# A change to a kernel

A Trainium2 kernel in raw Bass. Each change is traced through the code before it is run; then its result is given, and at the end why.

## The inputs

From the reference program:

~~~python
kernel_name = 'mk_gps_d1_gnn_r8_e88e23'
~~~

The reference program's inputs, by name, type and shape:

~~~text
x: float32 [6250, 256]
src: int32 [100000]
dst: int32 [100000]
L0_gnn_W1: float32 [256, 256]
L0_gnn_att_src1: float32 [4, 64]
L0_gnn_att_dst1: float32 [4, 64]
L0_gnn_b1: float32 [256]
L0_gnn_W2: float32 [256, 256]
L0_gnn_att_src2: float32 [4, 64]
L0_gnn_att_dst2: float32 [4, 64]
L0_gnn_b2: float32 [256]
L0_mix_Wqkv: float32 [1536, 256]
L0_mix_Wout: float32 [256, 512]
L0_mix_bout: float32 [256]
L0_ffn_gate_w: float32 [256, 16]
L0_ffn_gate_b: float32 [16]
L0_ffn_w1: float32 [16, 256, 512]
L0_ffn_b1: float32 [16, 512]
L0_ffn_w2: float32 [16, 512, 256]
L0_ffn_b2: float32 [16, 256]
L0_ffn_gamma: float32 [256]
L0_ffn_beta: float32 [256]
~~~

## The kernel

This version passes the check below. Parts that the changes do not touch are left out, as marked.

~~~python
from contextlib import ExitStack
import numpy as np
import concourse.bass as bass
from concourse import mybir
F32 = mybir.dt.float32
BF16 = mybir.dt.bfloat16
I32 = mybir.dt.int32
I16 = mybir.dt.int16
U32 = mybir.dt.uint32
ALU = mybir.AluOpType
ACT = mybir.ActivationFunctionType
AX = mybir.AxisListType
ds = bass.ds
# ... lines 14 to 16 left out
C = 256
H = 4
# ... lines 19 to 21 left out
KT = 8
CE = KT * P
SLOTS = 3
# ... lines 25 to 37 left out
NX = 16
FF = 512
A2 = 2 * N
XT = (A2 + NX * (P - 1)) // P
assert (E - FULL * CE) % KT == 0 and REST < P
def hold(eng, sem, value, tick):
    eng.wait_ge(sem, value)
    eng.sem_inc(tick, 1)
class Chain:
# ... lines 47 to 52 left out
    def hold(self, ins, tick):
        self.n += 1
        ins.then_inc(self.sem, 1)
        hold(self.eng, self.sem, self.base + self.n, tick)
# ... lines 57 to 60 left out
def skewed(eng, n, period, head, tail, stages):
# ... lines 62 to 64 left out
    def whole(t):
        for o, step in stages:
            if 0 <= t - o < n:
                step(t - o, (t - o) % period, (t - o) // period)
    for t in range(min(least, 0), start):
        whole(t)
    if turns:
        with eng.Fori(0, turns) as m:
            for r in range(period):
                for o, step in stages:
                    k = start + r - o
                    step(m * period + k, k % period, m + k // period)
# ... lines 77 to 79 left out
def tiles(eng, *stages):
    def told(step):
        return lambda i, q, u: step(i, q)
    skewed(eng, NT, BUFS, BUFS, 1, [(o, told(step)) for o, step in stages])
# ... lines 84 to 86 left out
    return not isinstance(i, int) or i >= n
def build(nc, a, out):
    dram = {}
    def scratch(name, shape, dt=F32):
        dram[name] = nc.dram_tensor(name, shape, dt, kind="Internal").ap()
        return dram[name]
    srcp = scratch("srcp", (NC * CE,), I32)
    codes_d = scratch("codes_d", (NC * CE,), I16)
    xnT_d = scratch("xnT_d", (NT, P, C))
    table = [scratch("table0", (NT * P, GW)), scratch("table1", (NT * P, GW))]
    xf_d = scratch("xf_d", ((NT + 1) * P, GW))
# ... lines 98 to 104 stand in the diff
        def stage(program, *args):
            own = []
            def sem(name):
                own.append(nc.alloc_semaphore(name=name))
                return own[-1]
            program(nc, *args, sem)
            nc.clear_and_free_semaphores(own)
            nc.all_engine_barrier()
        ident = sb("ident", [P, P])
        ones = sb("ones", [P, P])
        eps = sb("eps", [P, 1])
# ... lines 116 to 118 left out
        landed = sb("landed", [1, 2, XT], I32)
# ... lines 120 to 122 left out
        acc = sb("acc", [P, NT + 3, GW])
        extra = acc[:, NT, 0:4 * (NT + 1)].rearrange("p (t c) -> p t c", c=4)
        with ExitStack() as gnn:
            identb = sb("identb", [P, P], BF16, gnn)
            iota = sb("iota", [P, P], BF16, gnn)
            mixM = sb("mixM", [P, 2, C], F32, gnn)
# ... lines 129 to 131 left out
            vs = [w1[:, 11 + b, 0] for b in range(SLOTS)]
            xnT = [w1[:, 4 + b, 0, 0:C] for b in range(SLOTS)]
            wq, woutT, zmix = (w1[:, e].rearrange("p a (b f) -> p (a b) f", f=C) for e in (8, 9, 10))
            attention = (xnT_d, eps, wkvT, wq, woutT, zmix, sq, ks, vs, xnT, dotsT, mixM)
# ... lines 136 to 145 left out
            own = sb("own", [P, NT + 2, H], F32, gnn)
# ... lines 147 to 150 left out
            edges = (codes_d, partition, iota, acc, own, peak, parts, windows)
            attention_weights = (wkvT, wq, woutT, wext1)
            spare = w1[:, 14:16].rearrange("p e k f -> p (e k f)")
            ahead = w1[:, 12:16].rearrange("p e k f -> p (e k f)")
            hidden = (a, table[1], ident, dtab, wext1, spare)
            combine = (a, xnT_d, xf_d, moe_d, ident, ones, eps, mixM, hot, extra, w1, weights_in, ahead)
# ... lines 157 to 161 left out
            with ExitStack() as edge:
                idx = sb("idx", [P, SLOTS, KT], I32, edge)
                G = sb("gathered", [P, SLOTS, KT, GW], F32, edge)
                stage(bounds, 0, ident, ones, acc, dtab, own, peak, parts, wide, srcp, table[0], idx, G, firsts[0])
                stage(maxima, 0, srcp, table[0], ident, identb, iota, own, peak, parts, wide, windows)
                stage(gat_edges, 0, srcp, table[0], idx, G, firsts[0], *edges, attention, hidden)
                stage(bounds, 1, ident, ones, acc, dtab, own, peak, parts, wide, srcp, table[1], idx, G, firsts[1])
                stage(maxima, 1, srcp, table[1], ident, identb, iota, own, peak, parts, wide, windows)
                stage(gat_edges, 1, srcp, table[1], idx, G, firsts[1], *edges, None, combine)
        with ExitStack() as ffn:
            w2 = sb("w2", [P, NX, FF // P, C], F32, ffn)
            b1T = sb("b1T", [P, NX, FF // P], F32, ffn)
            stage(order, a, xf_d, ident, ones, hot, extra, token, expert_f, expert, landed, acc, w1, w1e, w2, b1T, weights_in)
            stage(experts, a, xf_d, moe_d, spare_d, ident, expert, expert_f, token, landed, w1, w1e, w2, b1T, acc, weights_in)
        stage(finish, a, moe_d, out, eps, ident, acc)
    nc.clear_and_free_semaphores([weights_in, *firsts[0], *firsts[1]])
def prepare(nc, a, srcp, codes_d, partition, ident, identb, ones, iota, eps, code, lower, upper, first_tile, passes,
            acc, dtab, dotsT, wext, attention_weights, sem):
    with ExitStack() as ctx:
# ... lines 181 to 244 left out
        def _(dve):
# ... lines 246 to 259 left out
            attention_columns(dve, weights, wext, att, attw)
# ... lines 261 to 325 left out
        def _(act):
            act.dma_start(wext[:, :, 0:C], a["L0_gnn_W1"].rearrange("(k p) n -> p k n", p=P)).then_inc(s["w_loaded"], 16)
# ... lines 328 to 354 left out
def project_inputs(nc, a, xnT_d, table, ident, eps, acc, dtab, wext, sem):
    with ExitStack() as ctx:
# ... lines 357 to 368 left out
        s = {n: sem("i_" + n) for n in ("x_in0", "x_in1", "x_in2", "x_in3", "xT_out0", "xT_out1", "xT_out2", "xT_out3", "xT_ps", "xT", "h_ps", "h_out",
                                        "h_stored", "stats", "root", "xn", "first", "norm", "tick")}
# ... lines 371 to 387 left out
        def _(dve):
            first, norm = Chain(dve, s["first"]), Chain(dve, s["norm"])
            def stats(i, q):
                first.at(i)
                dve.wait_ge(s[f"x_in{q}"], (i - q) * 16 // BUFS + 16)
                first.hold(dve.bn_stats(st[:, q % 2, :], x[:, q, :]), s["tick"])
# ... lines 394 to 403 left out
        def _(act):
            def project(i, q):
# ... lines 406 to 419 left out
            tiles(act, (0, root), (1, turned), (1, store_x), (2, project))
# ... lines 421 to 423 left out
        def _(pe):
            def project(i, q):
# ... lines 426 to 428 left out
                for kc in range(2):
                    ins = pe.matmul(psH[:, q % 2, 0:HW], xnT[:, q, kc, :], wext[:, kc, :], start=(kc == 0), stop=(kc == 1))
# ... lines 431 to 438 left out
            tiles(pe, (1, turn), (2, project))
def attention_columns(dve, chain, wext, att, attw):
    for j in range(2):
        for kc in range(2):
            chain.link(dve.tensor_tensor(attw[:, kc, :], wext[:, kc, 0:C], att[:, j, :], ALU.mult))
            chain.link(dve.tensor_reduce(wext[:, kc, C + j * H:C + (j + 1) * H], attw[:, kc, :].rearrange("p (h c) -> p h c", h=H), AX.X, ALU.add))
# ... lines 445 to 450 left out
def bounds(nc, layer, ident, ones, acc, dtab, own, peak, parts, wide, srcp, table, idx, G, ahead, sem):
    with ExitStack() as ctx:
# ... lines 453 to 459 left out
        spread = sb("bd_spread", [P, H])
        most = sb("bd_most", [P, 1])
        rest = sb("bd_rest", [P, NT + 2, H])
        ps = ctx.enter_context(nc.psum_tensor(f"bd_ps{layer}", [P, 512], F32))
        s = {n: sem(f"bd{layer}_{n}") for n in ("steps", "ends", "turned", "diagonal", "spread")}
        block = ctx.enter_context(nc.Block())
        @block.sync
        def _(sp):
            sp.dma_start(idx[:, 0, :], srcp[0:CE].rearrange("(p t) -> p t", t=KT)).then_inc(ahead[0], 16)
        @block.gpsimd
        def _(pool):
# ... lines 471 to 477 stand in the diff
            full = acc[:, 0:NT - 1, C:GW].rearrange("p i h -> p h i")
            chain.link(dve.tensor_reduce(low[:], full, AX.X, ALU.min))
            chain.link(dve.tensor_reduce(ends[:, 0:H], full, AX.X, ALU.max))
            chain.link(dve.tensor_tensor(low[0:LAST, :], low[0:LAST, :], acc[0:LAST, NT - 1, C:GW], ALU.min))
            chain.link(dve.tensor_tensor(ends[0:LAST, 0:H], ends[0:LAST, 0:H], acc[0:LAST, NT - 1, C:GW], ALU.max))
            dve.tensor_scalar(ends[:, H:2 * H], low[:], -1.0, None, ALU.mult).then_inc(s["ends"], 1)
            dve.wait_ge(s["turned"], 1)
            chain.link(dve.tensor_reduce(head[:], ps[0:2 * H, 0:P], AX.X, ALU.max))
            dve.tensor_scalar(diag[:], ident[0:2 * H, 0:2 * H], head[:, 0:1], None, ALU.mult).then_inc(s["diagonal"], 1)
            chain.link(dve.tensor_tensor(own[:], acc[:, 0:NT + 2, C:GW], dtab[:, 0:NT + 2, :], ALU.add))
            dve.scalar_tensor_tensor(own[:], own[:], SLOPE, own[:], ALU.mult, ALU.max)
# ... lines 489 to 507 left out
def maxima(nc, layer, srcp, table, ident, identb, iota, own, peak, parts, wide, windows, sem):
    with ExitStack() as ctx:
# ... lines 510 to 514 left out
        idx = sb("mx_idx", [P, KT], I32)
        dwin = sb("mx_dwin", [P, 6 * H], BF16)
# ... lines 517 to 521 left out
        hotT = sb("mx_hotT", [P, KT, P], BF16)
# ... lines 523 to 533 left out
        s = {n: sem(f"m{layer}_{n}") for n in ("idx_in", "dwin", "g_in", "pass", "hot", "turned", "hotT", "targets", "placed", "placedT",
                                               "read", "steps", "ends", "tick")}
        block = ctx.enter_context(nc.Block())
        def passes_over(eng, begin, step, end=None):
            rounds = eng.value_load(passes[0:1, 0:1], min_val=1, max_val=NT + 1)
            with eng.Fori(0, rounds) as r:
                begin(r)
                with eng.Fori(0, NC) as c:
                    step(r * NC + c, c)
# ... lines 543 to 547 left out
        def _(sp):
            def step(g, c):
                sp.wait_ge(s["read"], g + 1)
                sp.dma_start(idx[:], srcp[ds(c * CE, CE)].rearrange("(p t) -> p t", t=KT)).then_inc(s["idx_in"], 16)
            with far(sp):
                passes_over(sp, lambda r: None, step)
        @block.gpsimd
        def _(pool):
            def step(g, c):
                hold(pool, s["idx_in"], g * 16 + 16, s["tick"])
                for k in range(KT):
                    pool.indirect_dma_start(out=G[:, k, :], out_offset=None, in_=table,
                                            in_offset=bass.IndirectOffsetOnAxis(ap=idx[:, k:k + 1], axis=0)).then_inc(s["g_in"], 16)
            with far(pool):
                passes_over(pool, lambda r: None, step)
        @block.vector
        def _(dve):
            chain = Chain(dve, s["steps"])
            STEPS = 10
            def step(g, c):
                chain.at(g * STEPS)
                tile = dve.value_load(window_tile[0:1, ds(c, 1)], min_val=0, max_val=NT)
                for k in range(KT):
                    dve.tensor_scalar(hot[:, k, :], iota[:], code_r[:, ds(c * KT + k, 1)], None, ALU.is_equal).then_inc(s["hot"], 1)
                blend(dve, chain, dwin[:], half[:], parts, tile, lower[:, ds(c, 1)], upper[:, ds(c, 1)]).then_inc(s["dwin"], 1)
                dve.wait_ge(s["hot"], g * KT + KT)
                chain.link(dve.tensor_scalar(away[:], hot[:], BIG, -BIG, ALU.mult, ALU.add))
                dve.wait_ge(s["targets"], g + 1)
                chain.link(dve.tensor_reduce(target[:], psD[:].rearrange("p (k g) c h -> p k g h c", g=2)[:, :, 0, :, :], AX.X, ALU.add))
                dve.wait_ge(s["g_in"], g * 16 * KT + 16 * KT)
                ins = dve.tensor_tensor(z[:], target[:], G[:, :, C:GW], ALU.add)
                chain.link(ins)
                dve.sem_inc(s["read"], 1)
                chain.link(dve.scalar_tensor_tensor(z[:], z[:], SLOPE, z[:], ALU.mult, ALU.max))
                for k in range(KT):
                    for h in range(H):
                        dve.scalar_tensor_tensor(placed[:, h, :], hot[:, k, :], z[:, k, h:h + 1], away[:, k, :], ALU.mult, ALU.add).then_inc(s["placed"], 1)
                    dve.wait_ge(s["placedT"], g * KT + k + 1)
                    ins = dve.tensor_reduce(found[:, k, :], psV[:], AX.X, ALU.max)
                    if k == KT - 1:
                        chain.link(ins)
                    else:
                        ins.then_inc(s["tick"], 1)
                chain.link(dve.tensor_reduce(best[:], found[:].rearrange("p k h -> p h k"), AX.X, ALU.max))
                chain.link(dve.tensor_scalar(mine[:, 0, :], best[:], lower[:, ds(c, 1)], far_lo[:, ds(c, 1)], ALU.mult, ALU.add))
                chain.link(dve.tensor_scalar(mine[:, 1, :], best[:], upper[:, ds(c, 1)], far_hi[:, ds(c, 1)], ALU.mult, ALU.add))
                chain.link(dve.tensor_tensor(peak[:, ds(tile, 2), :], peak[:, ds(tile, 2), :], mine[:], ALU.max))
                assert chain.n == STEPS
            def end(r):
                dve.tensor_scalar(code_r[:], code_r[:], -SPREAD, None, ALU.add).then_inc(s["pass"], 1)
                dve.tensor_scalar(window_tile[:], window_tile[:], 1, NT, ALU.add, ALU.min).then_inc(s["pass"], 1)
                hold(dve, s["pass"], r * 2 + 7, s["tick"])
            with far(dve):
                dve.tensor_copy(code_r[:], code[:]).then_inc(s["pass"], 1)
                dve.tensor_copy(window_tile[:], first_tile[:]).then_inc(s["pass"], 1)
                dve.tensor_copy(peak[:], own[:]).then_inc(s["pass"], 1)
                dve.tensor_scalar(far_lo[:], upper[:], -BIG, None, ALU.mult).then_inc(s["pass"], 1)
                dve.tensor_scalar(far_hi[:], lower[:], -BIG, None, ALU.mult).then_inc(s["pass"], 1)
                dve.sem_inc(s["read"], 1)
                hold(dve, s["pass"], 5, s["tick"])
                passes_over(dve, lambda r: None, step, end)
# ... lines 609 to 611 left out
        def _(act):
            def step(g, c):
                act.wait_ge(s["turned"], g + 1)
                act.activation(hotT[:], psT[:], ACT.Copy).then_inc(s["hotT"], 1)
            with far(act):
                passes_over(act, lambda r: None, step)
        @block.tensor
        def _(pe):
            def step(g, c):
                pe.wait_ge(s["hot"], g * KT + KT)
                for k in range(KT):
                    ins = pe.transpose(psT[:, k, :], hot[:, k, :], identb[:])
                ins.then_inc(s["turned"], 1)
                pe.wait_ge(s["hotT"], g + 1)
                pe.wait_ge(s["dwin"], g + 1)
                for k in range(KT):
                    ins = pe.matmul(psD[:, 2 * k:2 * k + 2, :, :].rearrange("p g c h -> p (g c h)"), hotT[:, k, :], dwin[:], start=True, stop=True)
                ins.then_inc(s["targets"], 1)
                for k in range(KT):
                    pe.wait_ge(s["placed"], (g * KT + k) * H + H)
                    for h in range(H):
                        ins = pe.transpose(psV[:, h, :], placed[:, h, :], ident[:])
                    ins.then_inc(s["placedT"], 1)
            with far(pe):
                passes_over(pe, lambda r: None, step)
def gat_edges(nc, layer, srcp, table, idx, G, ahead, codes_d, partition, iota, acc, own, peak, parts, windows, attention, last, sem):
    with ExitStack() as ctx:
# ... lines 639 to 643 left out
        dwin = sb("dwin", [P, SLOTS, 6 * H], BF16)
        half = sb("half", [P, SLOTS, 6 * H], BF16)
        codes = sb("codes", [P, 2, CE], I16)
        mark = sb("mark", [P, 1])
        hotf = sb("hotf", [P, SLOTS, KT, P])
        hotT = sb("hotT", [P, 2, KT, P], BF16)
# ... lines 650 to 656 left out
        psA = pb("psA_e", [P, SLOTS, 512])
        if attention:
            xnT_d, eps, wkvT, wq, woutT, zmix, sq, ks, vs, xnT, dotsT, mixM = attention
            a, table_out, ident, dtab, wext, scratch = last
# ... lines 661 to 669 left out
        else:
            a, xnT_d, xf_d, moe_d, ident, ones, eps, mixM, pair_hot, extra, w1, weights_in, scratch = last
# ... lines 672 to 679 left out
                return scratch[:, taken[0] - n:taken[0]]
            x = [part(C) for b in range(SLOTS)]
            xnT = [part(C) for b in range(SLOTS)]
            hidden, xf, xfT, beta, gate = part(C), part(C), part(C), part(C), part(2 * NX).rearrange("p (k e) -> p k e", k=2)
            bias = part(2 * C)
            gbias = part(NX)
            logits = part(NT * NX).rearrange("p (t e) -> p t e", e=NX)
            st, mv, rs = part(6), part(2), part(3)
            masked = hotf[:].rearrange("p q k f -> p (q k f)")[:, 0:NT * NX].rearrange("p (t e) -> p t e", e=NX)
            number_i = sb("number_i", [P, NX], I32)
            number = sb("number", [P, NX])
            top = sb("top", [P, NT, 2])
# ... lines 692 to 698 stand in the diff
            names += ["xn_in0", "xn_in1", "xn_in2", "keys_ps", "values_ps", "squared", "kvsum", "kvroot", "ks", "vs", "dots", "key",
                      "relu", "projected", "out", "stored"]
        else:
# ... lines 702 to 708 stand in the diff
        PER_STORE = 16 if attention else 32
        def chunks(eng, begin, end, *stages):
            rounds = eng.value_load(passes[0:1, 0:1], min_val=1, max_val=NT + 1)
            with eng.Fori(0, rounds) as r:
                def told(step):
                    return lambda c, k, u: step(r * NC + c, c, k % SLOTS, k % 2, r * len(range(k % SLOTS, NC, SLOTS)) + u * 2 + k // SLOTS)
                def tile_of(step):
                    def even(c, k, u):
                        if k % 2 == 0:
                            b = k // 2
                            step(r * NT + (u * SLOTS + b), u * SLOTS + b, b, r * len(range(b, NT, SLOTS)) + u)
                    return even
                begin(r)
                skewed(eng, NC, 2 * SLOTS, 2, 2, [(o, tile_of(step) if by_tile else told(step)) for o, step, *by_tile in stages])
                end(r)
            return rounds
        def nothing(r):
            pass
        def new_pass(eng):
            return lambda r: hold(eng, s["pass"], r * 3 + 3, s["tick"])
        def new_dest(eng):
            return lambda r: hold(eng, s["dests"], r + 1, s["tick"])
# ... lines 731 to 738 left out
        def _(sp):
            def next_load(r):
                hold(sp, s["logits"], r * NC + NC + SLOTS, s["tick"])
                sp.dma_start(idx[:, 0, :], srcp[0:CE].rearrange("(p t) -> p t", t=KT)).then_inc(s["idx_in0"], 16)
            def load(g, c, q, par, use):
                if isinstance(c, int) and c == 0:
                    return
                hold(sp, s["logits"], g + 1, s["tick"])
                sp.dma_start(idx[:, q, :], srcp[ds(c * CE, CE)].rearrange("(p t) -> p t", t=KT)).then_inc(s[f"idx_in{q}"], 16)
            def load_codes(g, c, q, par, use):
                hold(sp, s["hotT"], g + 1, s["tick"])
                sp.dma_start(codes[:, par, :], codes_d[ds(c * CE, CE)].rearrange("(o e) -> o e", o=1).to_broadcast([P, CE])).then_inc(s[f"codes_in{par}"], 16)
            sp.sem_inc(s["stored"], PER_STORE)
            if attention:
# ... lines 753 to 758 left out
                rounds = chunks(sp, new_pass(sp), next_load, (0, load), (-1, load_codes), (1, load_x, True))
            else:
# ... lines 761 to 764 left out
                for rows in (xf_d, moe_d):
                    sp.dma_start(rows[NT * P:(NT + 1) * P, 0:C], mixM[:, 0, :]).then_inc(s["constants"], 16)
                sp.dma_start(gbias, a["L0_ffn_gate_b"].rearrange("(o e) -> o e", o=1).to_broadcast([P, NX])).then_inc(s["constants"], 16)
                def load_x(t, i, b, use):
                    n = rows_of(i)
                    sp.wait_ge(s["mixed"], t + 1)
                    sp.dma_start(x[b][0:n, :], a["x"][ds(i * P, n), :]).then_inc(s[f"x_in{b}"], 16)
                    sp.dma_start(xnT[b], xnT_d[ds(i, 1), :, :].rearrange("o p f -> (o p) f")).then_inc(s[f"x_in{b}"], 16)
                rounds = chunks(sp, new_pass(sp), next_load, (0, load), (-1, load_codes), (6, load_x, True))
            hold(sp, s["stored"], rounds * (PER_STORE * NT) + PER_STORE, s["tick"])
        @block.gpsimd
        def _(pool):
            steps = Chain(pool, s["dest_steps"])
            def dests():
                pool.tensor_scalar(dest[:], iota[0:1, 0:NT], behind[:, 0:1], float(NT + 2), ALU.add, ALU.min).then_inc(s["dests"], 1)
# ... lines 780 to 786 stand in the diff
                pool.wait_ge(s[f"idx_in{q}"], 16 * use + 16)
                hold(pool, s["added"], g + 1, s["tick"])
                gather_rows(q)
            def next_dests(r):
                hold(pool, s["idx_in0"], r * (16 * FIRST) + 16 * FIRST + 16, s["tick"])
                hold(pool, s["added"], r * NC + NC + SLOTS, s["tick"])
                gather_rows(0)
                hold(pool, s["stored"], r * (PER_STORE * NT) + PER_STORE * (NT + 1), s["tick"])
                pool.tensor_scalar(behind[:], behind[:], -SPREAD, None, ALU.add).then_inc(s["dest_steps"], 1)
                hold(pool, s["dest_steps"], r + 2, s["tick"])
                dests()
            if not attention:
                pool.iota(number_i[:], pattern=[[1, NX]], base=0, channel_multiplier=0).then_inc(s["number"], 1)
# ... lines 800 to 806 stand in the diff
            dve.sem_inc(s["target_read"], 1)
            dve.sem_inc(s["acc"], 2 * SLOTS)
            dve.sem_inc(s["hotT"], 2)
            dve.tensor_copy(mark[:], partition[:]).then_inc(s["pass"], 1)
            dve.tensor_copy(code_r[:], code[:]).then_inc(s["pass"], 1)
            dve.tensor_copy(window_tile[:], first_tile[:]).then_inc(s["pass"], 1)
            dve.tensor_tensor(own[:], own[:], peak[:], ALU.subtract).then_inc(s["own"], 1)
            dve.wait_ge(s["own_weights"], 1)
            for h in range(H):
                f = acc[:, 0:NT, h * CH:(h + 1) * CH]
                dve.tensor_tensor(f, f, acc[:, 0:NT, C + h:C + h + 1].to_broadcast([P, NT, CH]), ALU.mult).then_inc(s["own_terms"], 1)
            dve.wait_ge(s["own_terms"], H)
            chain, nears = Chain(dve, s["vsteps"]), Chain(dve, s["nears"])
            nears.link(dve.tensor_scalar(closing[:], passes[:], -SPREAD, NT + 2 * SPREAD, ALU.mult, ALU.add))
            STEPS = 1
            logit = Chain(dve, s["logit_steps"])
            target, maximum = (both[:].rearrange("p (k g) h -> p k g h", g=2)[:, :, g, :] for g in range(2))
            def one_hot(g, c, q, par, use):
                dve.wait_ge(s[f"codes_in{par}"], g * 8 - par * 8 + 16)
                dve.tensor_scalar(hotT[:, par, :, :].rearrange("p k f -> p (k f)"), codes[:, par, :], mark[:, 0:1], None, ALU.is_equal).then_inc(s["hotT"], 1)
                tile = dve.value_load(window_tile[0:1, ds(c, 1)], min_val=0, max_val=NT)
                chain.at(g * STEPS)
                blend(dve, chain, dwin[:, q, :], half[:, q, :], parts, tile, lower[:, ds(c, 1)], upper[:, ds(c, 1)]).then_inc(s["dwin"], 1)
            def edge_logits(g, c, q, par, use):
                logit.at(g * 2)
# ... lines 832 to 838 stand in the diff
            def placed(g, c, q, par, use):
                dve.wait_ge(s["added"], g + 1)
                dve.tensor_tensor(hotf[:, q, :, :], iota[:].rearrange("p (k f) -> p k f", k=1).to_broadcast([P, KT, P]),
                                  code_r[:, ds(c * KT, KT)].rearrange("p (k f) -> p k f", f=1).to_broadcast([P, KT, P]), ALU.is_equal).then_inc(s["hotf"], 1)
            def edge_scale(g, c, q, par, use):
                dve.wait_ge(s["weights"], g * 2 + 2)
                f = G[:, q, :, 0:C].rearrange("p k (h c) -> p k h c", h=H)
                w = psW[:, 0:KT * H].rearrange("p (k h c) -> p k h c", k=KT, c=1).to_broadcast([P, KT, H, CH])
                dve.tensor_tensor(f, f, w, ALU.mult).then_inc(s["scaled"], 1)
            def gain(g, c, q, par, use):
                first = dve.value_load(window_tile[0:1, ds(c, 1)], min_val=0, max_val=NT)
                dve.wait_ge(s["added"], g + 1 + SLOTS)
                for half_of, mask in enumerate((lower, upper)):
                    dve.wait_ge(s["acc"], g * 2 + 2 * SLOTS)
                    into = acc[:, ds(first + half_of, 1), :].rearrange("p o f -> p (o f)")
                    dve.scalar_tensor_tensor(into, psA[:, q, 0:GW], mask[:, ds(c, 1)], into, ALU.mult, ALU.add).then_inc(s["acc"], 1)
            def denominators(t, i, b, use):
                dve.wait_ge(s["hidden"], t + 1)
                if attention:
                    dve.wait_ge(s["out"], t * 2 + 2)
                hold(dve, s["acc"], t * 4 + (4 if isinstance(i, int) and i == NT - 1 else 6) + 2 * SLOTS, s["tick"])
                d = dest_of(dve, i)
                dve.reciprocal(rden[:], acc[:, ds(d, 1), C:GW].rearrange("p o h -> p (o h)")).then_inc(s["rden"], 1)
            def next_pass(r):
                dve.wait_ge(s["acc"], r * (2 * NC) + 2 * NC + 2 * SLOTS)
                dve.tensor_scalar(code_r[:], code_r[:], -SPREAD, None, ALU.add).then_inc(s["pass"], 1)
                dve.tensor_scalar(mark[:], mark[:], float(P), None, ALU.add).then_inc(s["pass"], 1)
# ... lines 866 to 869 left out
                dve.sem_inc(s["pass"], 1)
            if attention:
# ... lines 872 to 874 left out
                def keys(t, i, b, use):
# ... lines 876 to 879 left out
                    dve.wait_ge(s["dots"], t + SLOTS)
# ... lines 881 to 885 left out
                rounds = chunks(dve, both_new(dve), next_pass, (1, edge_logits), (1, placed), (1, edge_scale), (6, keys, True), (-1, one_hot), (3, gain), (5, denominators, True), (5, sums, True))
                hold(dve, s["dots"], rounds * NT + SLOTS, s["tick"])
# ... lines 888 to 894 left out
                dve.tensor_copy(mixM[:].rearrange("p k f -> p (k f)"), psM[:, 0:2 * C])
            else:
                steps = Chain(dve, s["end"])
                def stats(t, i, b, use):
                    hold(dve, s["mixed"], t + 1 + SLOTS, s["tick"])
                    dve.bn_stats(st, psY[:, 0:C]).then_inc(s["halves"], 1)
                    hold(dve, s["halves"], t + 1, s["tick"])
# ... lines 902 to 916 left out
                rounds = chunks(dve, both_new(dve), next_pass, (1, edge_logits), (1, placed), (8, scales, True), (1, edge_scale), (-1, one_hot), (3, gain), (5, denominators, True), (7, stats, True), (7, with_beta, True))
                hold(dve, s["gate_logits"], rounds * NT + 1, s["tick"])
                steps.link(dve.tensor_tensor(logits, logits, gbias.rearrange("p (t e) -> p t e", t=1).to_broadcast([P, NT, NX]), ALU.add))
                wide = number[:].rearrange("p (t e) -> p t e", t=1).to_broadcast([P, NT, NX])
                for k in range(2):
                    l = masked if k else logits
# ... lines 923 to 928 left out
                    if k == 0:
                        steps.link(dve.scalar_tensor_tensor(masked, h, -3e38, logits, ALU.mult, ALU.add))
# ... lines 931 to 940 left out
        def _(act):
            act.sem_inc(s["hidden"], 1)
            act.wait_ge(s["own"], 1)
            act.activation(acc[:, 0:NT, C:GW], own[:, 0:NT, :], ACT.Exp).then_inc(s["own_weights"], 1)
            def exps(g, c, q, par, use):
                act.wait_ge(s["logits"], g + 1 + SLOTS)
                act.activation(G[:, q, :, C:GW], t[:], ACT.Exp).then_inc(s["weights"], 1)
                act.activation(psW[:, 0:KT * H].rearrange("p (k h) -> p k h", h=H), t[:], ACT.Exp).then_inc(s["weights"], 1)
            def divide(t, i, b, use):
                d = dest_of(act, i)
                act.wait_ge(s["rden"], t + 1)
                if not attention:
                    act.wait_ge(s["yb"], t + 1)
                act.wait_ge(s["fin_turned" if attention else "mixed"], t + (1 if attention else SLOTS))
# ... lines 955 to 957 left out
            if attention:
                def squares(t, i, b, use):
                    act.wait_ge(s["keys_ps"], t + 1 + SLOTS)
                    act.wait_ge(s["values_ps"], t + 1 + SLOTS)
                    act.wait_ge(s["kvsum"], t + 1)
                    act.activation(sq, psKV[:], ACT.Square).then_inc(s["squared"], 1)
                    act.wait_ge(s["dots"], t + 1)
# ... lines 965 to 988 left out
                chunks(act, new_dest(act), nothing, (9, store, True), (6, roots, True), (1, exps), (6, divide, True), (5, squares, True), (7, relu, True), (8, copies, True))
            else:
                act.wait_ge(s["codes_in1"], 16)
                act.wait_ge(s["idx_in2"], 16)
# ... lines 993 to 1006 left out
                def gates(t, i, b, use):
                    act.wait_ge(s["gated"], t + 2)
                    act.activation(logits[:, ds(i, 1), :].rearrange("p o f -> p (o f)"), psG[:, 0:NX], ACT.Copy).then_inc(s["gate_logits"], 1)
# ... lines 1010 to 1016 left out
                chunks(act, new_dest(act), nothing, (9, store, True), (8, root, True), (1, exps), (13, gates, True), (11, xf_turned, True), (6, divide, True), (8, normalise, True))
                act.wait_ge(s["gap"], 1)
                act.activation(gap[:], gap[:], ACT.Exp).then_inc(s["exp"], 1)
        @block.tensor
        def _(pe):
            pe.sem_inc(s["added"], SLOTS)
            pe.sem_inc(s["fin_turned"], 1)
            def targets(g, c, q, par, use):
                pe.wait_ge(s["dwin"], g + 1)
                pe.wait_ge(s["hotT"], g + 3)
                pe.wait_ge(s["target_read"], g + 1)
                if attention and later(c, 1):
                    pe.wait_ge(s["scaled"], g)
# ... lines 1030 to 1035 stand in the diff
                pe.wait_ge(s["acc"], g * 2 + 2)
                for k in range(KT):
                    ins = pe.matmul(psA[:, q, 0:GW], hotf[:, q, k, :], G[:, q, k, :], start=(k == 0), stop=(k == KT - 1))
                ins.then_inc(s["added"], 1)
            if attention:
                def values(t, i, b, use):
                    pe.wait_ge(s[f"xn_in{b}"], 16 * use + 16)
                    pe.wait_ge(s["vs"], t + 1)
                    for kc in range(2):
                        ins = pe.matmul(psKV[:, 1, :], xnT[b][:, kc * P:(kc + 1) * P], wkvT[:, kc, 1, :], start=(kc == 0), stop=(kc == 1))
                    ins.then_inc(s["values_ps"], 1)
                def keys(t, i, b, use):
# ... lines 1048 to 1051 left out
                def dots(t, i, b, use):
# ... lines 1053 to 1058 left out
                    ins.then_inc(s["dots"], 1)
                def fin_turn(t, i, b, use):
                    pe.wait_ge(s["hidden"], t + 2)
                    pe.wait_ge(s["out"], t * 2 + 4)
                    for kc in range(2):
                        ins = pe.transpose(psF[:, kc * P:(kc + 1) * P], hidden[:, kc * P:(kc + 1) * P], ident[:])
                    ins.then_inc(s["fin_turned"], 1)
                def project(t, i, b, use):
                    pe.wait_ge(s["relu"], t + 1)
                    for kc in range(2):
                        ins = pe.matmul(psF[:, 0:HW], hidT[:, kc, :], wext[:, kc, :], start=(kc == 0), stop=(kc == 1))
                    ins.then_inc(s["projected"], 1)
                pe.sem_inc(s["dots"], SLOTS)
# ... lines 1072 to 1078 stand in the diff
                ins.then_inc(s["end"], 1)
                pe.wait_ge(s["end"], 10)
                for kc in range(2):
                    for hp in range(4):
                        ins = pe.matmul(psM[:, kc * C:(kc + 1) * C], wq[:, hp, kc * P:(kc + 1) * P], zmix[:, hp, :], start=(hp == 0), stop=(hp == 3))
                ins.then_inc(s["end"], 1)
            else:
                def mix(t, i, b, use):
                    pe.wait_ge(s[f"x_in{b}"], 32 * use + 32)
                    pe.wait_ge(s["hidden"], t + 2)
                    pe.wait_ge(s["xf"], t + 1)
                    for kc in range(2):
                        pe.matmul(psY[:, 0:C], xnT[b][:, kc * P:(kc + 1) * P], mixM[:, kc, :], start=(kc == 0), stop=False)
# ... lines 1092 to 1094 left out
                def fin_turn(t, i, b, use):
                    pe.wait_ge(s["xf"], t + 2)
                    pe.wait_ge(s["xfT"], t + 1)
                    for kc in range(2):
                        ins = pe.transpose(psX[:, kc * P:(kc + 1) * P], xf[:, kc * P:(kc + 1) * P], ident[:])
                    ins.then_inc(s["fin_turned"], 1)
                def gates(t, i, b, use):
                    pe.wait_ge(s["xfT"], t + 2)
                    pe.wait_ge(s["gate_logits"], t + 1)
                    for kc in range(2):
                        ins = pe.matmul(psG[:, 0:NX], xfT[:, kc * P:(kc + 1) * P], gate[:, kc, :], start=(kc == 0), stop=(kc == 1))
                    ins.then_inc(s["gated"], 1)
                pe.sem_inc(s["mixed"], SLOTS)
# ... lines 1108 to 1114 stand in the diff
            return ctx.enter_context(nc.sbuf_tensor(name, shape, dt))
        GROUP = 3
        groups = [range(g, min(g + GROUP, NT)) for g in range(0, NT, GROUP)]
        rest = w1e[:].rearrange("p a k f -> p (a k f)")[:, NT * 2 * NX:]
        b1, across, before, number = rest[0:NX * FF // P, 0:P], rest[:, P:2 * P], rest[:, 2 * P:3 * P], rest[:, 3 * P:3 * P + NT]
        work = sb("order_work", [P, 4 * NT * NX])
        size = NT * NX
        rank, both = (work[:, o:o + size].rearrange("p (t e) -> p t e", e=NX) for o in (0, 3 * size))
        total, carry = (work[:, o:o + size].rearrange("p (e t) -> p e t", t=NT) for o in (size, 2 * size))
        picked = both
        slots = work[:, 0:4 * GROUP * P].rearrange("p (b m f) -> p b m f", b=2, f=P)
# ... lines 1126 to 1180 left out
        def _(dve):
# ... lines 1182 to 1235 left out
            for b in range(2):
                chain.link(dve.tensor_scalar(before_i[:], earlier, float(1 - b), None, ALU.add))
                chain.link(dve.tensor_scalar(before_i[:], before_i[:], 1, None, ALU.arith_shift_right))
                chain.link(dve.tensor_scalar(landed[:, b, :], before_i[:], 16, 16, ALU.mult, ALU.add))
# ... lines 1240 to 1271 left out
def experts(nc, a, xf_d, moe_d, spare_d, ident, expert, expert_f, token, landed, w1, w1e, w2, b1T, acc, weights_in, sem):
    with ExitStack() as ctx:
# ... lines 1274 to 1287 left out
        s = {n: sem("x_" + n) for n in ("x0", "x1", "x2", "x3", "turned", "xT", "w1e", "hid_ps", "hidT", "o_ps", "o", "b2_0", "b2_1", "scaled", "summed0", "summed1", "source", "target", "share", "tick")}
        block = ctx.enter_context(nc.Block())
        def pairs(eng, *stages):
            def told(step):
                return lambda j, q, u: step(j, q)
            skewed(eng, XT, BUFS, BUFS, 0, [(n, told(step)) for n, step in stages])
# ... lines 1294 to 1323 left out
        def _(dve):
# ... lines 1325 to 1338 left out
            def number(j, q):
                if later(j, BUFS):
                    hold(dve, s["turned"], j - BUFS + 1, s["tick"])
                dve.tensor_copy(source[:, q:q + 1], token[:, ds(j, 1)]).then_inc(s["source"], 1)
            def number_again(j, q):
                if later(j, 2):
                    hold(dve, s[f"summed{q % 2}"], (j - q % 2) * 8 + 16, s["tick"])
# ... lines 1346 to 1384 left out
        def _(pool):
            def gather(j, q):
                hold(pool, s["source"], j + 1, s["tick"])
                pool.indirect_dma_start(out=x[:, q, :], out_offset=None, in_=xf_d,
                                        in_offset=bass.IndirectOffsetOnAxis(ap=source[:, q:q + 1], axis=0)).then_inc(s[f"x{q}"], 16)
            def add(j, q):
                all_before = [pool.value_load(landed[0:1, b, ds(j, 1)], min_val=16, max_val=8 * XT + 32) for b in range(2)]
                pool.wait_ge(s["scaled"], j + 1)
                pool.wait_ge(s["target"], j + 1)
                for b in range(2):
                    hold(pool, s[f"summed{b}"], all_before[b], s["tick"])
                pool.indirect_dma_start(out=moe_d, out_offset=bass.IndirectOffsetOnAxis(ap=target[:, q % 2:q % 2 + 1], axis=0),
                                        in_=scaled[:, q % 2, :], in_offset=None, compute_op=ALU.add).then_inc(s[f"summed{q % 2}"], 16)
# ... lines 1398 to 1402 left out
def finish(nc, a, moe_d, out, eps, ident, acc, sem):
    with ExitStack() as ctx:
# ... lines 1405 to 1416 left out
        s = {n: sem("f_" + n) for n in ("loaded", "halves", "stats", "root", "reciprocal", "centred", "inverse", "summed", "o", "tick")}
        s.update({f"{n}{q}": sem(f"f_{n}{q}") for n in ("moe", "out") for q in range(DEEP)})
        block = ctx.enter_context(nc.Block())
        def told(step):
            return lambda i, q, u: step(i, q)
        def deep(eng, *stages):
            skewed(eng, NT, DEEP, DEEP, 1, [(o, told(step)) for o, step in stages])
# ... lines 1424 to 1457 left out
        def _(dve):
# ... lines 1459 to 1461 left out
            def moments(i, q):
# ... lines 1463 to 1465 left out
                hold(dve, s["halves"], i + 1, s["tick"])
# ... lines 1467 to 1507 left out
~~~

## The check

Each version is built for the chip and then run in the instruction-level simulator with its race detector on. The run must end, and the outputs must be finite and agree with the reference within bounds. A version can fail by a data race, a semaphore race, a deadlock, NaN or inf, wrong values, a read of memory that it has not written, or a refusal by the build. The simulator fills memory that was never written with NaN and refuses most reads of bytes that still belong to an earlier tile.

## Change 1, to the kernel above

~~~diff
--- before.py
+++ after.py
@@ -98,7 +98,7 @@
     moe_d = scratch("moe_d", ((NT + 1) * P, C))
     spare_d = scratch("spare_d", (2, P, P))
     weights_in = nc.alloc_semaphore(name="weights_in")
-    firsts = [(nc.alloc_semaphore(name=f"ahead{l}_idx_in0"), nc.alloc_semaphore(name=f"ahead{l}_g_in0")) for l in range(2)]
+    firsts = [(nc.alloc_semaphore(name=f"ahead{l}_idx_in0"), nc.alloc_semaphore(name=f"ahead{l}_g_half0"), nc.alloc_semaphore(name=f"ahead{l}_g_in0")) for l in range(2)]
     with ExitStack() as top:
         def sb(name, shape, dt=F32, ctx=top):
             return ctx.enter_context(nc.sbuf_tensor(name, shape, dt))
@@ -471,7 +471,7 @@
             pool.wait_ge(ahead[0], 16)
             for k in range(KT):
                 pool.indirect_dma_start(out=G[:, 0, k, :], out_offset=None, in_=table,
-                                        in_offset=bass.IndirectOffsetOnAxis(ap=idx[:, 0, k:k + 1], axis=0)).then_inc(ahead[1], 16)
+                                        in_offset=bass.IndirectOffsetOnAxis(ap=idx[:, 0, k:k + 1], axis=0)).then_inc(ahead[1 + 2 * k // KT], 16)
         @block.vector
         def _(dve):
             chain = Chain(dve, s["steps"])
@@ -692,7 +692,7 @@
             which = sb("which", [P, NT, 2])
             gap = sb("gap", [P, NT])
             one = sb("one", [P, NT])
-        names = ["idx_in1", "idx_in2", "g_in1", "g_in2", "codes_in0", "codes_in1", "hotT", "hotf", "targets", "dwin", "own", "own_weights",
+        names = ["idx_in1", "idx_in2", "g_half1", "g_half2", "g_in1", "g_in2", "codes_in0", "codes_in1", "hotT", "hotf", "targets", "dwin", "own", "own_weights",
                  "own_terms", "target_read", "logits", "weights", "scaled", "added", "acc", "pass", "dests", "dest_steps", "vsteps", "logit_steps", "tick",
                  "nears", "constants", "rden", "hidden", "fin_turned", "end"]
         if attention:
@@ -702,7 +702,7 @@
             names += ["x_in0", "x_in1", "x_in2", "mixed", "halves", "moments", "yb", "root", "inverse", "scale", "xf", "stored", "xfT", "gated",
                       "gate_logits", "number", "gap", "exp", "bias"]
         s = {n: sem(f"g{layer}_{n}") for n in names}
-        s["idx_in0"], s["g_in0"] = ahead
+        s["idx_in0"], s["g_half0"], s["g_in0"] = ahead
         FIRST = len(range(0, NC, SLOTS))
         block = ctx.enter_context(nc.Block())
         assert NC == 2 * NT
@@ -780,7 +780,7 @@
             def gather_rows(q):
                 for k in range(KT):
                     pool.indirect_dma_start(out=G[:, q, k, :], out_offset=None, in_=table,
-                                            in_offset=bass.IndirectOffsetOnAxis(ap=idx[:, q, k:k + 1], axis=0)).then_inc(s[f"g_in{q}"], 16)
+                                            in_offset=bass.IndirectOffsetOnAxis(ap=idx[:, q, k:k + 1], axis=0)).then_inc(s[f"g_half{q}" if 2 * k < KT else f"g_in{q}"], 16)
             def gather(g, c, q, par, use):
                 if isinstance(c, int) and c == 0:
                     return
@@ -800,7 +800,8 @@
             steps.link(pool.tensor_scalar(behind[:], passes[:], -1.0, SPREAD, ALU.add, ALU.mult))
             dests()
             rounds = chunks(pool, nothing, next_dests, (0, gather))
-            hold(pool, s["g_in0"], rounds * (16 * KT * FIRST) + 16 * KT, s["tick"])
+            for landed in (s["g_half0"], s["g_in0"]):
+                hold(pool, landed, rounds * (8 * KT * FIRST) + 8 * KT, s["tick"])
         @block.vector
         def _(dve):
             dve.sem_inc(s["logits"], SLOTS)
@@ -832,7 +833,8 @@
                 dve.wait_ge(s["targets"], g + 1)
                 dve.tensor_reduce(both[:], (psD if attention else psD[:]).rearrange("p k c h -> p k h c"), AX.X, ALU.add).then_inc(s["target_read"], 1)
                 dve.wait_ge(s["target_read"], g + 2)
-                dve.wait_ge(s[f"g_in{q}"], 16 * KT * use + 16 * KT)
+                dve.wait_ge(s[f"g_half{q}"], 8 * KT * use + 8 * KT)
+                dve.wait_ge(s[f"g_in{q}"], 8 * KT * use + 8 * KT)
                 logit.link(dve.tensor_tensor(z[:], target, G[:, q, :, C:GW], ALU.add))
                 logit.link(dve.scalar_tensor_tensor(z[:], z[:], SLOPE, z[:], ALU.mult, ALU.max))
                 dve.tensor_tensor(t[:], z[:], maximum, ALU.subtract).then_inc(s["logits"], 1)
@@ -1030,6 +1032,24 @@
                 for k in range(KT):
                     ins = pe.matmul(psD[:, 2 * k:2 * k + 2, :, :].rearrange("p g c h -> p (g c h)"), hotT[:, par, k, :], dwin[:, q, :], start=True, stop=True)
                 ins.then_inc(s["targets"], 1)
+            idle_rhs = wext[:, 0, 0:C] if attention else mixM[:, 0, :]
+            def spare_products(q, n):
+                for _ in range(n):
+                    pe.matmul(psA[:, q, 0:C], ident[:], idle_rhs, start=True, stop=True)
+            def while_gathered(landed, n):
+                def step(g, c, q, par, use):
+                    pe.wait_ge(s["acc"], g * 2 + 2)
+                    pe.wait_ge(s[f"{landed}{q}"], 16 * KT // 2 * use + 16 * KT // 2)
+                    spare_products(q, n)
+                return step
+            def after_logits(g, c, q, par, use):
+                pe.wait_ge(s["logits"], g + 1 + SLOTS)
+            def after_placed(n):
+                def step(g, c, q, par, use):
+                    pe.wait_ge(s["acc"], g * 2 + 2)
+                    pe.wait_ge(s["hotf"], g + 1)
+                    spare_products(q, n)
+                return step
             def add(g, c, q, par, use):
                 pe.wait_ge(s["hotf"], g + 1)
                 pe.wait_ge(s["scaled"], g + 1)
@@ -1072,7 +1092,8 @@
                 pe.sem_inc(s["values_ps"], SLOTS)
                 pe.sem_inc(s["keys_ps"], SLOTS)
                 pe.sem_inc(s["projected"], 1)
-                chunks(pe, nothing, nothing, (1, targets), (5, keys, True), (8, project, True), (7, fin_turn, True), (7, dots, True), (2, add), (3, values, True))
+                chunks(pe, nothing, nothing, (1, targets), (2, add), (7, fin_turn, True), (7, dots, True), (8, project, True), (1, while_gathered("g_half", 1)),
+                       (1, after_logits), (5, keys, True), (4, values, True), (1, after_placed(2)))
                 pe.wait_ge(s["end"], 8)
                 for hp in range(4):
                     ins = pe.matmul(psKV[:, hp // 2, (hp % 2) * C:(hp % 2 + 1) * C], dotsT[:, hp, :], woutT[:, hp, :], start=True, stop=True)
@@ -1108,7 +1129,8 @@
                 pe.sem_inc(s["gated"], 1)
                 pe.wait_ge(s["constants"], 112)
                 pe.wait_ge(s["bias"], 1)
-                chunks(pe, nothing, nothing, (1, targets), (7, mix, True), (12, gates, True), (10, fin_turn, True), (2, add))
+                chunks(pe, nothing, nothing, (1, targets), (2, add), (12, gates, True), (10, fin_turn, True), (1, while_gathered("g_half", 2)), (7, mix, True),
+                       (1, while_gathered("g_in", 2)), (1, after_logits), (1, after_placed(3)))
 def order(nc, a, xf_d, ident, ones, hot, extra, token, expert_f, expert, landed, acc, w1, w1e, w2, b1T, weights_in, sem):
     with ExitStack() as ctx:
         def sb(name, shape, dt=F32):
~~~

### Trace

**1. The hunks.**
- `firsts`: each layer's tuple gains `g_half0`, giving three global semaphores per layer.
- `bounds`: the gather of row set k increments `ahead[1 + 2 * k // KT]`.
- `names` gains `g_half1` and `g_half2`; the unpack of `ahead` takes three.
- `gather_rows`: k 0..3 increment `g_half{q}`, k 4..7 increment `g_in{q}`.
- Pool's closing hold covers both semaphores, with 8*KT factors.
- `edge_logits` waits on both.
- PE gains spare fp32 matmuls into `psA[:, q, 0:C]`, reading `ident` and `wext` or `mixM`, with waits on acc, g_half, g_in, logits and hotf.
- PE stage lists for both layers are reordered; `values` goes from offset 3 to 4.

**2. Index and counts of the split.** `1 + 2 * k // KT` parses as 1 + (2k // 8): k = 0..3 gives 1, and k = 4..7 gives 2. The unpack order is idx_in0, g_half0, g_in0, so this matches `2 * k < KT`. Each use adds 4*16 = 64 per semaphore. The wait is `8 * KT * use + 8 * KT` = 64, 128, and so on. For slot 0, use 0 of pass 0 comes from `bounds`, giving 64 on each. PE's `16 * KT // 2 * use` evaluates left to right as 64*use. The values agree.

**3. Can a later gather fill an earlier count?** The gather of chunk g+3 into slot q holds `added >= g+4` after its own shift, which is `add(g)` done. PE's half waits for g precede `add(g)` in PE order, and DVE's waits precede `scaled`, which `add(g)` needs. Uses therefore never overlap, and 64*(use+1) needs all four DMAs in full.

**4. The end.** Slot 0 gets one gather in `bounds`, FIRST-1 in `gather` and one in `next_dests` per pass. The total per semaphore is 64 + rounds*64*FIRST, and the hold asks for `rounds * (8 * KT * FIRST) + 8 * KT`. This is equal. The last unread gather is awaited on both halves before the stage ends. `clear_and_free_semaphores([... *firsts[0], *firsts[1]])` takes in the third element too.

**5. Do spare products overwrite a sum that DVE still reads?** `psA` is [P, 3, 512] fp32, so each q is one 2 KiB bank. In pass 0, chunk g's spares write bank g%3, last read by `gain(g-3)`. Both spare steps wait `acc >= g*2+2`. For g = 0..2 the initial 6 suffices (2, 4, 6). For g = 3 it is 8, which is both halves of `gain(0)`. Closed for reads and for bank collision.

**6. Do spares land after the real sum?** `add(g)` runs at turn g+2, and the spares of g at turn g+1. Within turn t, `add(t-2)` touches bank (t-2)%3 and the spares touch bank (t-1)%3. The Trainium skill's TensorE page says MATMULs start and complete in program order, so `add`'s first product, `start=True` over 0:GW, overwrites the 256 columns and clears the bank's bits. The accumulation of one `add` is issued without a break. `added` comes from its last matmul, so the spares are over by then. Values stay unchanged.

**7. Operands.** `ident` is [P, P] F32 and unpacked in both branches. `mixM` is F32 [P, 2, C], written at the end of layer 0 and only read in layer 1's printed lines. `wext` in layer 0 is `wext1`, which is handed to `prepare` in `attention_weights`; the lines that fill it are left out. PE's printed attention branch has no constants wait before `project` reads it either, though that read waits on `relu`. An attention-column computation would write from column C on, outside 0:C. 256 moving columns with an fp32 output in PSUM is legal.

**8. Deadlock, layer 0, turn t.** `targets(t-1)` already waits `scaled >= g`, i.e. chunk t-2, so moving `add(t-2)` forward adds no new dependence in the steady state.
- `while_gathered(t-1)` needs `gain(t-4)`, which is in DVE turn t-1 and needs `add(t-4)` from PE turn t-2. It also needs the gather of t-1, held on `add(t-4)` as well.
- `after_logits(t-1)` needs DVE's first stage of turn t, which needs `targets(t-1)`, already issued.
- `after_placed(t-1)` needs DVE's second stage, with `added >= t`, i.e. `add(t-4)`.

None needs a later PE stage. The logits threshold g+1+3 matches the initial SLOTS.

**9. Does `keys`, now late, block anyone PE waits on?** `keys(T)` is at PE turn 2T+5. Its consumer `squares(T)` sits in ACT turn 2T+5 after `exps(2T+4)`. Of ACT's stages, DVE's edge_logits, placed and edge_scale of that turn need only `exps`, so PE's `after_logits` is met before `keys`. `copies(T)` in ACT turn 2T+8 needs `project(T)`, which stands before the new waits of PE turn 2T+8. `fin_turn(T)` at 2T+7 serves `relu` in the same turn, also before them.

**10. `values` at offset 4.** It runs at turn 2T+4 instead of 2T+3. Its consumer `squares(T)` is at turn 2T+5. It still precedes `keys(T)`, so any reuse of `xnT[b]` guarded by either is kept. Its `vs >= t+1` wait only gets easier. The waits in lines 1048 to 1058 are left out; dots(T-1) now precedes keys(T), and printed `squares(T)` asks only `dots >= T+1`, i.e. dots(T-3).

**11. Layer 1.** `targets` has no scaled wait here, so `add(t-2)` before `gates` and `fin_turn` is a real move. It needs DVE turn t-1 through `scales` and `edge_scale`. `scales(T)` at turn 2T+8 stands on stats(T) of turn 2T+7, which needs `mix(T)` in PE turn 2T+7, a turn before the dependent `add`. ACT's turn t-1 `exps` comes after turn t-2's gates (PE offset 12 against ACT 13) and xf_turned (10 against 11), all issued in earlier PE turns.
- `mix(T)` now follows `while_gathered("g_half")` of chunk 2T+6. That needs gain(2T+3) in DVE turn 2T+6, and stats(T), which waits for mix, is only in turn 2T+7. No cycle.
- `while_gathered("g_in")` needs only Pool, whose gather hangs on add(2T+3).

**12. Pass boundary.** At g = (r+1)*NC, `g_half0` needs the gather in `next_dests`. This is held on `added >= r*NC + NC + SLOTS`, all adds of pass r, which PE has issued while draining. `next_load` holds logits of the whole pass, also done. `use` becomes (r+1)*FIRST, so it asks 64*((r+1)*FIRST + 1), as in step 4. Maximum offsets stay 8 and 12.

**13. Weighing.** No fault follows from the printed lines. The riskiest access is the spare product into `psA[:, q, 0:C]`; `pe.wait_ge(s["acc"], g * 2 + 2)` closes it against `gain` in pass 0, and `start=(k == 0)` in `add` closes it against wrong sums. What remains is the unseen filling of `wext1` and the unseen waits in dots and keys. The forecast is a pass.

Verdict before the run: it passes the check (chance of passing: 86 in 100).

### Result

The version passed the check. It also gave the right result on a Trainium2 chip.

## Why change 1 passed

A near version failed with a semaphore race:

~~~text
SemaphoreRace: PE (I-6575) waits for semaphore $107 g0_g_in1 >= 96, which can be met by Pool (I-2114) (incremented it to 16), Pool (I-2117) (incremented it to 32), Pool (I-2120) (incremented it to 48), Pool (I-2123) (incremented it to 64), Pool (I-2126) (incremented it to 80), Pool (I-2129) (incremented it to 96) and also by Pool (I-2120) (incremented it to 48), Pool (I-2123) (incremented it to 64), Pool (I-2126) (incremented it to 80), Pool (I-2129) (incremented it to 96), Pool (I-2132) (incremented it to 112), Pool (I-2135) (incremented it to 128): on hardware the wait may pass after either.
~~~

From that version to this one (the hunks that bear on the fault; 4 others are left out):

~~~diff
--- before.py
+++ after.py
@@ -472,5 +472,5 @@
             for k in range(KT):
                 pool.indirect_dma_start(out=G[:, 0, k, :], out_offset=None, in_=table,
-                                        in_offset=bass.IndirectOffsetOnAxis(ap=idx[:, 0, k:k + 1], axis=0)).then_inc(ahead[1], 16)
+                                        in_offset=bass.IndirectOffsetOnAxis(ap=idx[:, 0, k:k + 1], axis=0)).then_inc(ahead[1 + 2 * k // KT], 16)
         @block.vector
         def _(dve):
@@ -781,5 +781,5 @@
                 for k in range(KT):
                     pool.indirect_dma_start(out=G[:, q, k, :], out_offset=None, in_=table,
-                                            in_offset=bass.IndirectOffsetOnAxis(ap=idx[:, q, k:k + 1], axis=0)).then_inc(s[f"g_in{q}"], 16)
+                                            in_offset=bass.IndirectOffsetOnAxis(ap=idx[:, q, k:k + 1], axis=0)).then_inc(s[f"g_half{q}" if 2 * k < KT else f"g_in{q}"], 16)
             def gather(g, c, q, par, use):
                 if isinstance(c, int) and c == 0:
@@ -833,5 +834,6 @@
                 dve.tensor_reduce(both[:], (psD if attention else psD[:]).rearrange("p k c h -> p k h c"), AX.X, ALU.add).then_inc(s["target_read"], 1)
                 dve.wait_ge(s["target_read"], g + 2)
-                dve.wait_ge(s[f"g_in{q}"], 16 * KT * use + 16 * KT)
+                dve.wait_ge(s[f"g_half{q}"], 8 * KT * use + 8 * KT)
+                dve.wait_ge(s[f"g_in{q}"], 8 * KT * use + 8 * KT)
                 logit.link(dve.tensor_tensor(z[:], target, G[:, q, :, C:GW], ALU.add))
                 logit.link(dve.scalar_tensor_tensor(z[:], z[:], SLOPE, z[:], ALU.mult, ALU.max))
@@ -1038,5 +1040,5 @@
                 def step(g, c, q, par, use):
                     pe.wait_ge(s["acc"], g * 2 + 2)
-                    pe.wait_ge(s[f"g_in{q}"], 16 * KT * use + 16 * landed)
+                    pe.wait_ge(s[f"{landed}{q}"], 16 * KT // 2 * use + 16 * KT // 2)
                     spare_products(q, n)
                 return step
@@ -1091,5 +1093,5 @@
                 pe.sem_inc(s["keys_ps"], SLOTS)
                 pe.sem_inc(s["projected"], 1)
-                chunks(pe, nothing, nothing, (1, targets), (2, add), (7, fin_turn, True), (7, dots, True), (8, project, True), (1, while_gathered(6, 1)),
+                chunks(pe, nothing, nothing, (1, targets), (2, add), (7, fin_turn, True), (7, dots, True), (8, project, True), (1, while_gathered("g_half", 1)),
                        (1, after_logits), (5, keys, True), (4, values, True), (1, after_placed(2)))
                 pe.wait_ge(s["end"], 8)
@@ -1128,6 +1130,6 @@
                 pe.wait_ge(s["constants"], 112)
                 pe.wait_ge(s["bias"], 1)
-                chunks(pe, nothing, nothing, (1, targets), (2, add), (12, gates, True), (10, fin_turn, True), (1, while_gathered(5, 2)), (7, mix, True),
-                       (1, while_gathered(8, 2)), (1, after_logits), (1, after_placed(3)))
+                chunks(pe, nothing, nothing, (1, targets), (2, add), (12, gates, True), (10, fin_turn, True), (1, while_gathered("g_half", 2)), (7, mix, True),
+                       (1, while_gathered("g_in", 2)), (1, after_logits), (1, after_placed(3)))
 def order(nc, a, xf_d, ident, ones, hot, extra, token, expert_f, expert, landed, acc, w1, w1e, w2, b1T, weights_in, sem):
     with ExitStack() as ctx:
~~~

The place that could most easily have broken is PE waiting part-way through a slot's gather. `gather_rows` issues eight indirect DMAs without a wait between them. In the near version all eight raise one semaphore, and `while_gathered(6, 1)` waits for `16 * KT * use + 16 * landed`, which is 96 at use 0. The message names that wait on `g0_g_in1`: increments I-2114 to I-2129 can meet it, and so can I-2120 to I-2135. Any six of eight DMAs make 96, so the count does not say which rows landed. The Trainium skill's DMA page supports this: DMAs are not completed in issue order, and a count shared by DMAs in flight does not identify one.

Here k 0 to 3 raise `g_half{q}` and k 4 to 7 raise `g_in{q}`. Each use adds 4 × 16 = 64, and PE waits `16 * KT // 2 * use + 16 * KT // 2`, so 64 needs all four in full. The next gather into the slot cannot fill that count early: it holds `added >= g + 1`, which for chunk g+3 requires `add(g)`, and PE issues that after its waits for g. DVE waits for both semaphores before reading G. The spare products do not read G, and their bank is guarded by `pe.wait_ge(s["acc"], g * 2 + 2)`. The rule that decides is the checker's, stated in the message.

The trace in hindsight. The forecast was right. Steps 2 and 3 decided it: 64 per use on each semaphore, met only by four whole DMAs, with no overlap between uses. One false detail is in step 11: mix(T) in PE turn 2T+7 is called "a turn before the dependent `add`". DVE turn 2T+8 scales chunk 2T+7, which `add` takes in PE turn 2T+9, two turns later; the conclusion of no cycle stands. Steps 7 and 10 rested on left-out lines for the filling of `wext1` and for waits in `dots` and `keys`. The simulator pass settles those doubts for the checker's run, and the separate chip run gave the right result.

To carry over. When a wait is added part-way through a batch of DMAs in flight together, check that every increment of that semaphore that its threshold does not count is ordered after the wait or after the increments that it counts. A partial count of DMAs that nothing orders needs its own semaphore for the subset, also where the waiting engine does not read the data.
